# Selective-scan cross block followed by a ternary-quantised gated feed-forward layer

A Trainium2 kernel in raw Bass, and a series of changes to it. Each change is traced through the code, then its result is given.

The kernel projects a context through a short convolution and a selective scan. It gates the scan result with a normalised `x`, adds a residual, and applies a quantised gate/up/down feed-forward layer. `_units` walks 16 scan units of 16 states each and threads feed-forward work for older tiles into numbered slots: `norm` and `gates` for `t1`, `round_h` and the late gates for `t2`, `down_out` for `t3`. `_flush` then finishes the tiles that remain after the last unit, sorting each engine's entries by slot. Tensor does matmuls and transposes into PSUM; Scalar does activations and PSUM copies; Vector does scans, products and statistics; GpSimd does some products and the `pow` steps of `x_rstd` and `h_rstd`; Sync issues the `x`, B-row and output DMAs. The cross-engine order rests on counting semaphores such as `f_hm`, `f_rh`, `f_bn`, `f_xqT` and `f_o`, which are raised on completion and waited for by value.

## The inputs

The reference program's inputs, by name, type and shape:

~~~text
x: float32 [4, 512, 512]
ctx_1024: float32 [4, 512, 256]
g_xattn: float32 [1]
g_ffn: float32 [1]
L0_xattn_in_proj_w: float32 [512, 256]
L0_xattn_conv_w: float32 [512, 1, 4]
L0_xattn_conv_b: float32 [512]
L0_xattn_x_proj_w: float32 [48, 512]
L0_xattn_dt_proj_w: float32 [512, 16]
L0_xattn_dt_proj_b: float32 [512]
L0_xattn_A_log: float32 [512, 16]
L0_xattn_D: float32 [512]
L0_ffn_w_gate: float32 [2048, 512]
L0_ffn_w_up: float32 [2048, 512]
L0_ffn_w_down: float32 [512, 2048]
~~~

## The kernel

This version passes the check below. Parts that the changes do not touch are left out, as marked.

~~~python
from contextlib import ExitStack
import concourse.bass as bass
from concourse import mybir
F32 = mybir.dt.float32
BF16 = mybir.dt.bfloat16
FP8 = mybir.dt.float8e4
ALU = mybir.AluOpType
ACT = mybir.ActivationFunctionType
AX = mybir.AxisListType.X
P = 128
BATCH, L, D = 4, 512, 512
DC = 256
NS = 16
RANK = 16
TAPS = 4
F = 2048
NT = D // P
UNITS = BATCH * NT
KC = DC // P
NPROJ = RANK + 2 * NS
GW = 256
FC = F // GW
FK = F // P
WCH = 2048
NW = D * F // P // WCH
LN_EPS, RMS_EPS, Q_EPS = 1e-5, 1e-6, 1e-5
MAGIC = 1.5 * 2.0 ** 23
CH = 2
NCH = NS // CH
NDB = 4
NPR = 4
DK = 3
DPARTS = -(-FK // DK)
HR = FK // 4
VE, RR, NMR, M2, REC, XS, SS, MSQ, RH, F1, M3, REC2, FAC, MH = range(14)
CS, CC, OSC = (14, 15), (16, 17), (18, 19)
LEAD = 32
class Chain:
    def __init__(self, eng, sem, base, lead=0, apart=None):
        self.eng, self.sem, self.at, self.apart = eng, sem, base + lead, apart
    def do(self, ins):
        ins.then_inc(self.sem, 1)
        self.at = self.at + 1
    def settle(self):
        self.eng.wait_ge(self.sem, self.at)
        if self.apart is not None and not isinstance(self.at, int):
            self.apart(self.eng)
    def step(self, ins):
        self.do(ins)
        self.settle()
def build(nc, x, ctxT, g_x, g_f, w_in, w_conv, b_conv, w_xp, w_dt, b_dt, a_log, d_skip, w_gate, w_up, w_down,
          b_rows, out):
    with ExitStack() as stack:
        def sb(name, shape, dt=F32):
            return stack.enter_context(nc.sbuf_tensor(name, shape, dt))
        def ps(name, shape, dt=F32):
            return stack.enter_context(nc.psum_tensor(name, shape, dt))
        def sem(name):
            return stack.enter_context(nc.semaphore(name))
# ... lines 60 to 95 left out
        def carve(area, at, cols, dt=F32):
            v = area[:, at:at + cols]
            return v if dt == F32 else v.bitcast(dt)
# ... lines 99 to 109 left out
        def h_of(t):
            return h_main if not isinstance(t, int) or t < UNITS - NT or t % 2 else h_late
# ... lines 112 to 144 left out
        S = {n: sem(n) for n in names}
# ... lines 146 to 154 left out
        def alone(eng):
            eng.sem_inc(S["tick"], 1)
        def w(eng, name, value):
            if isinstance(value, int) and value <= 0:
                return
            eng.wait_ge(S[name], value + (LEAD if name in primed else 0))
            if not isinstance(value, int) and eng is nc.gpsimd:
                alone(eng)
        def prime(eng, text):
            for name in text.split():
                eng.sem_inc(S[name], LEAD)
        def chain(eng, name, base):
            return Chain(eng, S[name], base, LEAD if name in primed else 0)
        def inc(ins, name):
            ins.then_inc(S[name], 1)
        def phase1_done(eng):
            w(eng, "k_dt", UNITS)
            w(eng, "c_bst", 16 * BATCH)
        def ternary(m, c):
            return wq_gu[:, c, :, m, :] if m < 2 else wq_dn[:, NT * c:NT * c + NT, :]
        def as_ternary(m, v):
            return v.rearrange("p (c f) -> p c f", f=GW if m < 2 else D)
        def raw(m, c):
            return stage[m][:, c * WCH:(c + 1) * WCH] if isinstance(c, int) else stage[m][:, bass.ds(c * WCH, WCH)]
        abs_out = wq_dn[:, 0:2 * NT, :].rearrange("p k d -> p (k d)").bitcast(BF16)
        W_STEPS = {
# ... lines 181 to 188 left out
        GATE_SLOT = {"pe": {c: 9 + c for c in range(FC)}, "act": {c: 10 + c for c in range(FC - 2)},
                     "dve": {c: 11 + c for c in range(FC - 2)}}
        LATE_GATES = {FC - 2: 0, FC - 1: 0}
        def gate_bank(c):
            return pG[(c + 1) % 2]
        def merged(s, slots, tables):
            steps = {}
            for t in tables:
                for n, fs in t.items():
                    steps.setdefault(n, []).extend(fs)
            if isinstance(s, int):
                for n, fs in W_STEPS.get(s, {}).items():
                    for name, arg in fs:
                        if name in slots:
                            steps.setdefault(n, []).append(lambda f=slots[name], a=arg: f(a))
            return steps
        @block.sync
        def _(sp):
            prime(sp, prime_by["sp"])
            for b in range(BATCH):
                sp.dma_start(ctx_sb[:, :, b, :], ctxT[b].rearrange("(k p) l -> p k l", p=P)).then_inc(S["c_ctx0" if b == 0 else "c_ctx"], 16)
                if b == 0:
                    sp.dma_start(w_in_sb, w_in.rearrange("(k p) e -> p k e", p=P)).then_inc(S["c_small"], 16)
# ... lines 212 to 221 left out
            def store_b(b):
                w(sp, "k_xd", 2 * b + 2)
                sp.dma_start(at(b_rows, b), xd[RANK:RANK + NS, :]).then_inc(S["c_bst"], 16)
            def at(t, b):
                return t[b] if isinstance(b, int) else t[bass.ds(b, 1)].rearrange("a l d -> (a l) d")
            def load_unit(r, k):
                s = NT * r + k
                w(sp, "s_zn", s - 1)
                w(sp, "s_x1", s - 1)
                xb, t, j = at(x, r), k % NT, k % 2
                sp.dma_start(xz[j], xb[t * P:(t + 1) * P, :]).then_inc(S[f"d_xz{j}"], 16)
                sp.dma_start(xr[j].rearrange("p (t c) -> p t c", t=NT),
                             xb[:, t * P:(t + 1) * P].rearrange("(t p) c -> p t c", p=P)).then_inc(S[f"d_xr{j}"], 16)
            def load_b(r):
                for q in range(4):
                    if not (isinstance(r, int) and r == 0):
                        w(sp, "s_dbu", (r * NT - 1) * NCH + 2 * q + 2)
                    sp.dma_start(b_bc[:, 4 * q:4 * q + 4, :], at(b_rows, r)[4 * q:4 * q + 4, :].partition_broadcast(P)).then_inc(S[f"d_bbc{q}"], 16)
            def store(r, k):
                t = NT * r + k
                if isinstance(t, int) and t < 0:
                    return
                while k < 0:
                    r, k = r - 1, k + NT
                w(sp, "f_o", t + 1)
                sp.dma_start(at(out, r)[k * P:(k + 1) * P, :], o_buf[k % 2]).then_inc(S[f"d_out{k % 2}"], 16)
            def span(r):
                for k in range(-1, NT - 1):
                    load_unit(r, k + 1)
                    if k == -1:
                        load_b(r)
                    store(r, k - 6)
# ... lines 254 to 256 left out
            load_b(0)
            w(sp, "k_u", UNITS)
            load_unit(0, 0)
            load_unit(0, 1)
# ... lines 261 to 272 left out
            for j in range(2):
                w(sp, f"d_out{j}", 16 * UNITS // 2)
        @block.tensor
        def _(pe):
# ... lines 277 to 280 left out
            def project(b):
                for t in range(NT):
                    w(pe, "k_tap", 4 * (2 * b + t // 2) - 4)
                    for k in range(KC):
                        mm = pe.matmul(px[t], w_in_sb[:, k, t * P:(t + 1) * P], _row(ctx_sb[:, k, :, :], b),
                                       start=(k == 0), stop=(k == KC - 1))
                    inc(mm, "k_px")
# ... lines 288 to 291 left out
            def w_total(m):
                w(pe, "k_abs", NW * m + NW)
                bank = (pC[:, 0, :], pG[1][:, :], pG[0][:, :])[m]
                inc(pe.matmul(bank[:, 0:NW], ones[:, :], w_sum[:, NW * m:NW * m + NW], start=True, stop=True), "k_ws")
            w_total(0)
            w(pe, "c_w", 7 * 16)
            with pe.Fori(0, BATCH) as b:
# ... lines 299 to 304 left out
                for k in range(NT):
                    mm = pe.transpose(pT[:, k * NPROJ:(k + 1) * NPROJ], xd[0:NPROJ, k * P:(k + 1) * P], ident[0:NPROJ, 0:NPROJ])
                inc(mm, "k_tr")
                for t in range(NT):
# ... lines 309 to 313 left out
            def c_bcast(s, n):
                if n == 0:
                    w(pe, "s_ccur", s + 1)
                w(pe, "s_mul", s * NS + n - 1)
                for k in range(NT):
                    mm = pe.transpose(pC[:, n % 2, k * P:(k + 1) * P], c_cur[:, k, n:n + 1].to_broadcast([P, P]), ident[:, :])
                inc(mm, "s_cb")
            def y_sum(n, src):
                for k in range(NT):
                    mm = pe.matmul(pY[:, k * P:(k + 1) * P], src[:, k * P:(k + 1) * P], ident[:, :], is_transpose=True,
                                   start=(n == 0 and k == 0), stop=(n == NS and k == NT - 1), skip_group_check=True)
                inc(mm, "s_ytr")
            def z_transpose(s, done):
                w(pe, "s_sz", s + 1)
                w(pe, "f_o", done)
                for i, src in enumerate((zt, zn)):
                    for k in range(NT):
                        mm = pe.matmul(pT[:, k * P:(k + 1) * P], src[:, k * P:(k + 1) * P], ident[:, :], is_transpose=True,
                                       start=(i == 0 and k == 0), stop=(i == 1 and k == NT - 1), skip_group_check=True)
                inc(mm, "s_szp")
            def norm(t, j, bank, at, before):
                def xq_tr():
                    w(pe, "f_xm", t + 1)
                    for name, value in before:
                        w(pe, name, value)
                    for k in range(NT):
                        mm = pe.transpose(bank[:, k * P:(k + 1) * P], xn[:, k * P:(k + 1) * P], ident[:, :])
                    inc(mm, "f_xqp")
                return {at: [xq_tr]}
            def gates(t, j, slots, shared):
                def gate_up(c):
                    if c == 0:
                        w(pe, "f_xqT", t + 1)
                    if shared and c < 2:
                        w(pe, "f_hqT", HR * t - 1 + c)
                    w(pe, "f_h", FC * t + c - 1)
                    alone(pe)
                    for k in range(NT):
                        mm = pe.matmul(gate_bank(c)[:, :], xqT[j][:, k, :], wq_gu[:, k, c, :, :].rearrange("p m f -> p (m f)"),
                                       start=(k == 0), stop=(k == NT - 1))
                    inc(mm, "f_gu")
                return {slot: [lambda c=c: gate_up(c)] for c, slot in slots.items()}
            def round_h(t, j, banks, slots, shared):
                def hq_tr(r):
                    w(pe, "f_hm", HR * t + r + 1)
                    if r == 1 and shared:
                        w(pe, "f_xqT", t + 2)
                    w(pe, "f_hqT", HR * t + r - len(banks) + 1)
                    for k in range(4):
                        mm = pe.transpose(banks[r % len(banks)][:, k * P:(k + 1) * P], h_of(t)[:, (4 * r + k) * P:(4 * r + k + 1) * P],
                                          ident[:, :])
                    inc(mm, "f_hqp")
                return _at((slots[r], lambda r=r: hq_tr(r)) for r in range(HR))
            def down_out(t, j, before):
                def down(part):
                    if part == 0:
                        w(pe, "f_hqT", HR * t + HR)
                        w(pe, "f_o", t)
                        for name, value in before:
                            w(pe, name, value)
                        alone(pe)
                    for k in range(part * DK, min(part * DK + DK, FK)):
                        mm = pe.matmul(pT[:, :], hqT[j][:, k, :], wq_dn[:, k, :], start=(k == 0), stop=(k == FK - 1))
                    if part == DPARTS - 1:
                        inc(mm, "f_dn")
                return {part: [lambda part=part: down(part)] for part in range(DPARTS)}
            def unit(s, j, t1, t2, t3):
                tables = [{8: [lambda: z_transpose(s, 0 if t3 is None else t3 + 1)]}]
                if t3 is not None:
                    tables.append(down_out(t3, j, [("s_szT", s)]))
                if t1 is not None:
                    tables.append(norm(t1, j, pG[0], 5, [("f_h", FC * t1)]))
                if t2 is not None:
                    tables.append(round_h(t2, 1 - j, (pG[1], pG[0]), (5, 7, 7, 9), True))
                if t1 is not None:
                    tables.append(gates(t1, j, GATE_SLOT["pe"], True))
                steps = merged(s, {"sum": w_total}, tables)
                for n in range(NS + 1):
                    if n < NS:
                        c_bcast(s, n)
                    if n >= 1:
                        if n == 1:
                            w(pe, "s_y", s)
                        w(pe, "s_mul", s * NS + n)
                        y_sum(n - 1, p_st[(n - 1) % NPR])
                    for f in steps.get(n, []):
                        f()
                w(pe, "s_skip", s + 1)
                y_sum(NS, du_skip)
            _units(pe, unit)
            _flush(lambda t, j: norm(t, j, pT[:, :], 8.2, [("s_szT", UNITS), ("f_o", t - 2)]),
                   lambda t, j: gates(t, j, {c: c for c in range(FC)}, False),
                   lambda t, j: round_h(t, j, [pA[:, 0, :], pA[:, 1, :], pC[:, 0, :], pC[:, 1, :]], (5.6, 6.6, 7.6, 8.6), False),
                   lambda t, j: down_out(t, j, [("s_szT", UNITS), ("f_xqT", min(t + 3, UNITS))]))
        @block.gpsimd
        def _(gp):
            prime(gp, prime_by["gp"])
            inc(gp.memset(ident[:, :], 0.0), "k_const")
            inc(gp.memset(ones[:, :], 1.0), "k_const")
            inc(gp.memset(neg_half[:, :], -0.5), "k_const")
            w(gp, "k_const", 3)
            inc(gp.affine_select(out=ident[:, :], in_=ident[:, :], compare_op=ALU.not_equal, fill=1.0, base=0,
                                 pattern=[[-1, P]], channel_multiplier=1), "k_const")
            w(gp, "k_const", 4)
            inc(gp.tensor_copy(ident_b[:, :], ident[:, :]), "k_const")
            inc(gp.memset(dtl[0:32, :], 1.0), "k_const")
            with gp.Fori(0, BATCH) as b:
                for t in range(NT):
# ... lines 422 to 424 left out
            with gp.Fori(0, BATCH) as b:
                for t in range(NT):
                    i = b * NT + t
                    w(gp, "k_d1", i + 1)
                    inc(gp.tensor_tensor(d_buf[t], _row(dt_all, i), d_buf[t], ALU.subtract), "k_c")
            w(gp, "k_st", 2 * UNITS)
            zc = chain(gp, "k_zs", 0)
            zc.step(gp.tensor_scalar(z_rstd[:, :], z_mv[:, :, 1], LN_EPS, None, ALU.add))
# ... lines 433 to 436 left out
            def residual(s, j):
                w(gp, "s_y", s + 1)
                w(gp, f"d_xr{j}", (s // 2) * 16 + 16)
                inc(gp.tensor_tensor(_row(dt_all, s), szT[:, :], xr[j], ALU.add), "s_x1")
            def z_gate(s):
                w(gp, "s_zt", s + 1)
                inc(gp.tensor_tensor(zt[:, :], zt[:, :], zn[:, :], ALU.mult), "s_sz")
            def x_rstd(t):
                w(gp, "f_bn", 3 * t + 3)
                w(gp, "f_xn", t)
                inc(gp.tensor_tensor(sm[:, RR:RR + 1], sm[:, VE:VE + 1], neg_half[:, 0:1], ALU.pow), "f_rr")
            def h_rstd(t):
                w(gp, "f_mh", 3 * t + 3)
                inc(gp.tensor_tensor(sm[:, RH:RH + 1], sm[:, MSQ:MSQ + 1], neg_half[:, 0:1], ALU.pow), "f_rh")
            def unit(s, j, t1, t2, t3):
                w(gp, "s_dbu", s * NCH - NCH)
                inc(gp.tensor_tensor(du[j], _row(dt_all, s), _row(u2_all, s), ALU.mult), "s_du")
                w(gp, "s_du", s + 1)
                for c in range(NCH):
                    if c % 2 == 0:
                        w(gp, f"d_bbc{c // 2}", (s // NT) * 16 + 16)
                    w(gp, "s_scan", s * NS + CH * (c - NDB) + CH)
                    inc(gp.tensor_tensor(db[c % NDB], du[j].rearrange("p (a l) -> p a l", a=1).to_broadcast([P, CH, L]),
                                         b_bc[:, CH * c:CH * c + CH, :], ALU.mult), "s_dbu")
                    if c == 2 and not (isinstance(s, int) and s == 0):
                        residual(s - 1, 1 - j)
                    if c == 3:
                        if t1 is not None:
                            x_rstd(t1)
                        if t2 is not None:
                            h_rstd(t2)
                        z_gate(s)
            _units(gp, unit)
            residual(UNITS - 1, 1)
            _flush(lambda t, j: {3: [lambda: x_rstd(t)]}, None, lambda t, j: {3.5: [lambda: h_rstd(t)]}, None)
        @block.scalar
        def _(act):
            prime(act, prime_by["act"])
            def w_abs(m, c, chunk, dst):
                inc(act.activation(dst, chunk, ACT.Abs, accum_out=w_sum[:, NW * m + c:NW * m + c + 1] if isinstance(c, int)
                                   else w_sum[:, bass.ds(c + NW * m, 1)], saturate=False), "k_abs")
            def w_scale(m, chunk):
                inc(act.activation(chunk, chunk, ACT.Copy, scale=w_inv[:, m:m + 1], bias=MAGIC), "k_p1")
            w(act, "c_small", 48)
            def conv_starts(b, q):
                for t in (2 * q, 2 * q + 1):
                    i = b * NT + t
                    w(act, "k_px", i + 1)
                    w(act, "k_u", i - 3)
                    inc(act.activation(xc[t], px[t], ACT.Identity, scale=w_cv[:, t, TAPS - 1:TAPS], bias=b_cv[:, t:t + 1]), "k_acc")
                    inc(act.activation(xb[t][:, 1:L], px[t][:, 0:L - 1], ACT.Copy, scale=w_cv[:, t, TAPS - 2:TAPS - 1]), "k_acc")
            def silu_tanhs(b, q):
                for t in (2 * q, 2 * q + 1):
                    w(act, "k_conv", b * NT + t + 1)
                    inc(act.activation(th[t], xc[t], ACT.Tanh, scale=0.5), "k_th")
            def gate_sum(b):
                w(act, "k_abs", b)
                w_abs(0, b, raw(0, b), abs_out)
# ... lines 495 to 506 left out
            with act.Fori(0, BATCH) as b:
                w(act, "k_xdp", b + 1)
                w(act, "c_bst", 16 * b)
                inc(act.activation(xd[0:NPROJ, :], pY[0:NPROJ, :], ACT.Copy, scale=0.5), "k_xd")
                inc(act.activation(dtl[0:RANK, :], pY[0:RANK, :], ACT.Copy, scale=0.5), "k_xd")
                w(act, "k_tr", b + 1)
                inc(act.activation(xdT[:, bass.ds(b, 1), :, :].rearrange("p a t n -> p (a t n)"), pT[:, 0:NT * NPROJ],
                                   ACT.Copy, scale=0.5), "k_xdT")
                w(act, "k_st", NT * b + NT)
                for t in range(NT):
# ... lines 517 to 520 left out
                for t in range(NT):
                    i = b * NT + t
                    w(act, "k_av", i + 1)
                    alone(act)
                    inc(act.activation(_row(dt_all, i), _row(dt_all, i), ACT.Exp, scale=-1.0), "k_e")
                for t in range(NT):
                    i = b * NT + t
                    w(act, "k_e", i + 1)
                    w(act, "k_dt", i - 3)
                    alone(act)
                    inc(act.activation(l_buf[t], _row(dt_all, i), ACT.Ln, bias=1.0), "k_ln")
                w(act, "k_abs", NW + b)
                w_abs(1, b, raw(1, b), abs_out)
# ... lines 534 to 537 left out
            def p1(mc):
                w(act, "k_wm", 3 * mc[0] + 3)
                w(act, "k_ws", mc[0] + 1)
                w_scale(mc[0], raw(*mc))
            def p3(mc):
                w(act, "k_p2", NW * mc[0] + mc[1] + 1)
                inc(act.activation(ternary(*mc), as_ternary(mc[0], raw(*mc)), ACT.Copy, bias=-MAGIC, saturate=False), "k_p3")
            def absolute(mc):
                w(act, "c_g2", 16)
                w(act, "k_abs", NW * mc[0] + mc[1])
                w_abs(mc[0], mc[1], raw(*mc), abs_out)
            def norm(t, j, bank, at):
                def normalise():
                    w(act, "f_nm", t + 1)
                    w(act, "f_xqp", t)
                    inc(act.activation(xn.rearrange("p (a c) -> p a c", a=NT), _tile(x1, t), ACT.Identity, scale=sm[:, RR:RR + 1],
                                       bias=sm[:, NMR:NMR + 1]), "f_xn")
                def scale_x():
                    w(act, "f_xs", 6 * t + 6)
                    inc(act.activation(xn, xn, ACT.Copy, scale=sm[:, XS:XS + 1], bias=MAGIC), "f_xm")
                def copy_xqT():
                    w(act, "f_xqp", t + 1)
                    w(act, "f_gu", FC * (t - 1))
                    inc(act.activation(xqT[j], bank.rearrange("p (k t) -> p k t", t=P), ACT.Copy, bias=-MAGIC), "f_xqT")
                return {at[0]: [normalise], at[1]: [scale_x], at[2]: [copy_xqT]}
            def gates(t, j, slots):
                def gate_tanh(c):
                    w(act, "f_gu", FC * t + c + 1)
                    w(act, "f_h", FC * t + c - 1)
                    inc(act.activation(t_buf[c % 2], gate_bank(c)[:, 0:GW], ACT.Tanh, scale=sm[:, CS[j]:CS[j] + 1]), "f_t")
                return _at((slot, lambda c=c: gate_tanh(c)) for c, slot in slots.items())
            def round_h(t, j, banks, slots):
                h = h_of(t)
                def squares():
                    w(act, "f_h", FC * t + FC)
                    w(act, "f_sq", t)
                    inc(act.activation(sq_out, h, ACT.Square, accum_out=sm[:, SS:SS + 1]), "f_sq")
                def scale_h(r):
                    w(act, "f_hs", 5 * t + 5)
                    quarter = h[:, 4 * r * P:(4 * r + 4) * P]
                    inc(act.activation(quarter, quarter, ACT.Copy, scale=sm[:, FAC:FAC + 1], bias=MAGIC), "f_hm")
                def copy_hqT(r):
                    w(act, "f_hqp", HR * t + r + 1)
                    w(act, "f_dn", t - 1)
                    inc(act.activation(hqT[j][:, 4 * r:4 * r + 4, :], banks[r % len(banks)].rearrange("p (k t) -> p k t", t=P),
                                       ACT.Copy, bias=-MAGIC), "f_hqT")
                rounds = range(HR)
                return _at([(slots[0], squares)] + [(slots[1][r], lambda r=r: scale_h(r)) for r in rounds]
                           + [(slots[2][r], lambda r=r: copy_hqT(r)) for r in rounds])
            def unit(s, j, t1, t2, t3):
                def exponential(n):
                    w(act, "s_scan", s * NS + n - 1)
                    inc(act.activation(pA[:, n % 2, :], _row(dt_all, s), ACT.Exp,
                                       scale=a_neg[:, bass.ds(s, 1), n:n + 1].rearrange("p a n -> p (a n)")), "s_exp")
                def z_norm():
                    w(act, f"d_xz{j}", (s // 2) * 16 + 16)
                    w(act, "s_szp", s)
                    inc(act.activation(zn[:, :], xz[j], ACT.Identity, scale=z_rstd[:, bass.ds(s, 1)],
                                       bias=z_nmr[:, bass.ds(s, 1)]), "s_zn")
                    w(act, "s_zn", s + 1)
                    inc(act.activation(zt[:, :], zn[:, :], ACT.Tanh, scale=0.5), "s_zt")
                def z_copy():
                    w(act, "s_szp", s + 1)
                    w(act, "s_x1", s)
                    inc(act.activation(szT[:, :], pT[:, :], ACT.Copy, scale=tgate[:, 0:1]), "s_szT")
                def skip():
                    w(act, "s_ytr", (NS + 1) * s)
                    inc(act.activation(du_skip, _row(u2_all, s), ACT.Copy, scale=d_half[:, bass.ds(s, 1)]), "s_skip")
                tables = []
                if t2 is not None:
                    tables.append(gates(t2, 1 - j, LATE_GATES))
                tables.append({0: [z_norm], 9: [z_copy], 14: [skip]})
                if t1 is not None:
                    tables.append(norm(t1, j, pG[0], (2, 4, 6)))
                if t2 is not None:
                    tables.append(round_h(t2, 1 - j, (pG[1], pG[0]), (1, (4, 5, 6, 7), (6, 8, 8, 10))))
                if t1 is not None:
                    tables.append(gates(t1, j, GATE_SLOT["act"]))
                steps = merged(s, {"p1": p1, "p3": p3, "abs": absolute}, tables)
                exponential(0)
                w(act, "s_cb", s * NS)
                inc(act.activation(c_cur[:, :, :], xdT[:, bass.ds(s // NT, 1), :, RANK + NS:NPROJ].rearrange("p a t n -> p (a t) n"),
                                   ACT.Copy), "s_ccur")
                for n in range(NS):
                    if n + 1 < NS:
                        exponential(n + 1)
                    for f in steps.get(n, []):
                        f()
            _units(act, unit)
            _flush(lambda t, j: norm(t, j, pT[:, :], (5.2, 7.2, 9)), lambda t, j: gates(t, j, {c: c for c in range(FC)}),
                   lambda t, j: round_h(t, j, [pA[:, 0, :], pA[:, 1, :], pC[:, 0, :], pC[:, 1, :]],
                                          (1.2, (4.5, 5.5, 6.5, 7.5), (6.6, 7.6, 8.6, 9.6))), None,
                   lambda t, j: gates(t, j, LATE_GATES))
        @block.vector
        def _(dve):
            prime(dve, prime_by["dve"])
            w(dve, "c_small", 48)
            def taps(b, q):
                tc = chain(dve, "k_tap", 4 * (2 * b + q))
                for lag in (2, 3):
                    for t in (2 * q, 2 * q + 1):
                        if lag == 2:
                            w(dve, "k_acc", 2 * (b * NT + t) + 2)
                        else:
                            w(dve, "k_tap", 4 * (2 * b + q) + 1 + t % 2)
                        v = xb[t][:, lag:L]
                        tc.do(dve.scalar_tensor_tensor(out=v, in0=px[t][:, 0:L - lag], scalar=w_cv[:, t, TAPS - 1 - lag:TAPS - lag],
                                                       in1=v, op0=ALU.mult, op1=ALU.add))
            def silus(b, q):
                for t in (2 * q, 2 * q + 1):
                    i = b * NT + t
                    w(dve, "k_th", i + 1)
                    inc(dve.scalar_tensor_tensor(out=_row(u2_all, i), in0=th[t], scalar=1.0, in1=xc[t],
                                                 op0=ALU.add, op1=ALU.mult), "k_u")
            _pairs(dve, taps, silus)
            def w_means(m):
                mc = chain(dve, "k_wm", 3 * m)
                w(dve, "k_ws", m + 1)
                bank = (pC[:, 0, :], pG[1][:, :], pG[0][:, :])[m]
                mc.step(dve.tensor_reduce(w_mean[:, m:m + 1], bank[:, 0:NW], AX, ALU.add))
                mc.step(dve.tensor_scalar(w_mean[:, m:m + 1], w_mean[:, m:m + 1], 1.0 / (F * D), Q_EPS, ALU.mult, ALU.max))
                mc.step(dve.reciprocal(w_inv[:, m:m + 1], w_mean[:, m:m + 1]))
                if m == 1:
                    inc(dve.tensor_scalar(k_gate[:, :], w_mean[:, 0:1], 0.5 / 127.0, None, ALU.mult), "k_a")
                    inc(dve.tensor_scalar(k_prod[:, :], w_mean[:, 0:1], 0.5 / 127.0 ** 2, w_mean[:, 1:2], ALU.mult, ALU.mult), "k_a")
                if m == 2:
                    inc(dve.tensor_scalar(k_out[:, :], w_mean[:, 2:3], 1.0 / 127.0, tgate[:, 1:2], ALU.mult, ALU.mult), "k_a")
            def w_clip(chunk):
                inc(dve.tensor_scalar(chunk, chunk, MAGIC - 1.0, MAGIC + 1.0, ALU.max, ALU.min), "k_p2")
            w_means(0)
            w(dve, "k_a", 2)
# ... lines 669 to 672 left out
            for c in range(NW):
                w(dve, "k_p1", c + 1)
                w_clip(raw(0, c))
                w(dve, "k_p2", c + 1)
                inc(dve.tensor_scalar(ternary(0, c), as_ternary(0, raw(0, c)), -MAGIC, None, ALU.add, saturate=False), "k_p3")
            w(dve, "c_x", 16)
            with dve.Fori(0, BATCH) as b:
# ... lines 680 to 691 left out
                for t in range(NT):
# ... lines 693 to 695 left out
                    inc(dve.tensor_tensor(_row(dt_all, i), l_buf[t], d_buf[t], ALU.add), "k_dt")
            w(dve, "k_st", UNITS)
            for i in range(UNITS):
                inc(dve.bn_aggr(z_mv[:, i, :], st_x[:, i, :]), "k_st")
            phase1_done(dve)
            w(dve, "k_a", 3)
            def p2(mc):
                w(dve, "k_p1", NW * mc[0] + mc[1] + 1)
                w_clip(raw(*mc))
            col = lambda i: sm[:, i:i + 1]
            def norm(t, j, at):
                def stats():
                    bc = chain(dve, "f_bn", 3 * t)
                    w(dve, "s_x1", (t // NT) * NT + NT)
                    w(dve, "f_rr", t)
                    bc.step(dve.bn_stats(st6, _tile(x1, t)))
                    alone(dve)
                    bc.step(dve.bn_aggr(mv, st6))
                    bc.do(dve.tensor_scalar(col(VE), mv[:, 1:2], 1.0 + RMS_EPS, RMS_EPS * LN_EPS, ALU.mult, ALU.add))
                def nmr():
                    w(dve, "f_rr", t + 1)
                    inc(dve.tensor_scalar(col(NMR), mv[:, 0:1], -1.0, col(RR), ALU.mult, ALU.mult), "f_nm")
                xc_ = chain(dve, "f_xs", 6 * t)
                cs, cc = col(CS[j]), col(CC[j])
                def x_max():
                    w(dve, "f_xn", t + 1)
                    xc_.do(dve.tensor_reduce(col(M2), xn, AX, ALU.max, apply_absolute_value=True))
                def x_clip():
                    xc_.settle()
                    xc_.do(dve.tensor_scalar(col(M2), col(M2), Q_EPS, None, ALU.max))
                def x_recip():
                    xc_.settle()
                    xc_.do(dve.reciprocal(col(REC), col(M2)))
                    xc_.do(dve.tensor_scalar(cs, col(M2), k_gate[:, :], None, ALU.mult))
                    xc_.do(dve.tensor_scalar(cc, col(M2), k_prod[:, :], col(M2), ALU.mult, ALU.mult))
                def x_scale():
                    xc_.settle()
                    xc_.do(dve.tensor_scalar(col(XS), col(REC), 127.0, None, ALU.mult))
                a, b, c = at
                return {a: [stats], b: [nmr], c: [x_max], c + .02: [x_clip], c + .04: [x_recip], c + .06: [x_scale]}
            def gates(t, j, slots):
                h = h_of(t)
                def gated(c):
                    w(dve, "f_t", FC * t + c + 1)
                    inc(dve.scalar_tensor_tensor(out=t_buf[c % 2], in0=t_buf[c % 2], scalar=1.0, in1=gate_bank(c)[:, 0:GW],
                                                 op0=ALU.add, op1=ALU.mult), "f_a")
                def times_up(c):
                    w(dve, "f_a", FC * t + c + 1)
                    inc(dve.tensor_tensor(h[:, c * GW:(c + 1) * GW], t_buf[c % 2], gate_bank(c)[:, GW:2 * GW], ALU.mult), "f_h")
                return _at([x for c, slot in slots.items() for x in ((slot - .5, lambda c=c: gated(c)), (slot, lambda c=c: times_up(c)))])
            def round_h(t, j, at):
                cc, osc = col(CC[j]), col(OSC[j])
                hc = chain(dve, "f_hs", 5 * t)
                def h_max():
                    w(dve, "f_h", FC * t + FC)
                    inc(dve.tensor_reduce(col(MH), h_of(t), AX, ALU.max, apply_absolute_value=True), "f_mh")
                def mean_sq():
                    mc = chain(dve, "f_mh", 3 * t + 1)
                    w(dve, "f_sq", t + 1)
                    mc.step(dve.tensor_scalar(col(MSQ), col(SS), cc, cc, ALU.mult, ALU.mult))
                    mc.do(dve.tensor_scalar(col(MSQ), col(MSQ), 1.0 / F, RMS_EPS, ALU.mult, ALU.add))
                def h_factor():
                    w(dve, "f_rh", t + 1)
                    hc.do(dve.tensor_scalar(col(F1), cc, col(RH), None, ALU.mult))
                def h_clip():
                    w(dve, "f_mh", 3 * t + 1)
                    hc.settle()
                    hc.do(dve.tensor_scalar(col(M3), col(MH), col(F1), Q_EPS, ALU.mult, ALU.max))
                def h_recip():
                    hc.settle()
                    hc.do(dve.reciprocal(col(REC2), col(M3)))
                    hc.do(dve.tensor_scalar(osc, col(M3), k_out[:, :], None, ALU.mult))
                def h_scale():
                    hc.settle()
                    hc.do(dve.tensor_scalar(col(FAC), col(REC2), 127.0, col(F1), ALU.mult, ALU.mult))
                a, b, c = at
                return {a: [h_max], b: [mean_sq], c + .01: [h_factor], c + .03: [h_clip], c + .05: [h_recip], c + .07: [h_scale]}
            def down_out(t, j):
                def output():
                    w(dve, "f_dn", t + 1)
                    w(dve, f"d_out{j}", (t // 2) * 16)
                    inc(dve.scalar_tensor_tensor(out=o_buf[j].rearrange("p (a c) -> p a c", a=NT),
                                                 in0=pT[:, :].rearrange("p (a c) -> p a c", a=NT), scalar=col(OSC[j]),
                                                 in1=_tile(x1, t), op0=ALU.mult, op1=ALU.add), "f_o")
                return {6: [output]}
            def unit(s, j, t1, t2, t3):
                tables = []
                if t2 is not None:
                    tables.append(gates(t2, 1 - j, LATE_GATES))
                    tables.append(round_h(t2, 1 - j, (1, 2, 3)))
                if t1 is not None:
                    tables.append(norm(t1, j, (0, 1, 3)))
                    tables.append(gates(t1, j, GATE_SLOT["dve"]))
                if t3 is not None:
                    tables.append(down_out(t3, j))
                steps = merged(s, {"mean": w_means, "p2": p2}, tables)
                for n in range(NS + 1):
                    if n < NS:
                        w(dve, "s_exp", s * NS + n + 1)
                        w(dve, "s_dbu", s * NCH + n // CH + 1)
                        w(dve, "s_mul", s * NS + n - 1)
                        inc(dve.tensor_tensor_scan(h_st[n % 2], pA[:, n % 2, :], db[(n // CH) % NDB][:, n % CH, :], 0.0,
                                                   ALU.mult, ALU.add), "s_scan")
                    _run(steps, n - .5, n)
                    if n >= 1:
                        m = n - 1
                        w(dve, "s_scan", s * NS + m + 1)
                        w(dve, "s_cb", s * NS + m + 1)
                        w(dve, "s_ytr", (NS + 1) * s + m - NPR + (0 if m < NPR else 1))
                        inc(dve.tensor_tensor(p_st[m % NPR], h_st[m % 2], pC[:, m % 2, :], ALU.mult), "s_mul")
                    _run(steps, n, n + .5)
                w(dve, "s_ytr", (NS + 1) * (s + 1))
                w(dve, "s_szT", s + 1)
                inc(dve.tensor_tensor(szT[:, :], pY[:, :], szT[:, :], ALU.mult), "s_y")
            _units(dve, unit)
            _flush(lambda t, j: norm(t, j, (2.2, 4.1, 6.2)), lambda t, j: gates(t, j, {c: c + 1 for c in range(FC)}),
                   lambda t, j: round_h(t, j, (1.2, 3.2, 4.2)), down_out, lambda t, j: gates(t, j, LATE_GATES))
def _row(t, s):
    return t[:, bass.ds(s, 1), :].rearrange("p a l -> p (a l)")
def _tile(x1, t):
    return x1[:, bass.ds((t // NT) * NT, NT), bass.ds(t % NT, 1), :].rearrange("p a t c -> p a (t c)")
def _pairs(eng, early, late):
    def body(b, first):
        early(b, 0)
        if not first:
            late(b - 1, 1)
        early(b, 1)
        late(b, 0)
    body(0, True)
    with eng.Fori(1, BATCH) as b:
        body(b, False)
    late(BATCH - 1, 1)
def _units(eng, unit):
    for s in range(NT + 2):
        unit(s, s % 2, s - NT if s >= NT else None, s - NT - 1 if s > NT else None, None)
    with eng.Fori(NT // 2 + 1, UNITS // 2) as p:
        for j in range(2):
            s = 2 * p + j
            unit(s, j, s - NT, s - NT - 1, s - NT - 2)
def _at(pairs):
    table = {}
    for slot, f in pairs:
        table.setdefault(slot, []).append(f)
    return table
def _run(steps, lo, hi):
    for slot in sorted(k for k in steps if lo <= k < hi):
        for f in steps[slot]:
            f()
def _flush(norm, gates, round_h, down_out, late_gates=None):
    def run(parts):
        steps = {}
        for f, t, shift in parts:
            if f is not None and 0 <= t < UNITS:
                for slot, fs in f(t, t % 2).items():
                    steps.setdefault(slot + shift, []).extend(fs)
        _run(steps, -NS, 2 * NS)
    t = UNITS - NT
    run([(late_gates, t - 1, -2), (norm, t, -2), (round_h, t - 1, 0), (gates, t, 8), (down_out, t - 2, 8), (norm, t + 1, 8)])
    for t in range(UNITS - NT + 1, UNITS + 2):
        run([(round_h, t - 1, 0), (gates, t, 0), (down_out, t - 2, 0)] + ([(norm, t + 1, 0)] if t + 1 < UNITS else []))
_OUT = (BATCH, L, D)
def kernel(**inputs):
    import numpy as np
    import concourse.bacc as bacc
    from concourse.bass_utils import run_bass_kernel_spmd
    pre = "L0_xattn_"
    a = {n: np.asarray(v) for n, v in inputs.items()}
    by_partition = lambda v: v.reshape((NT, P) + v.shape[1:]).swapaxes(0, 1)
    arrays = {
        "x": a["x"],
        "ctxT": a["ctx_1024"].transpose(0, 2, 1),
        "g_x": a["g_xattn"],
        "g_f": a["g_ffn"],
        "w_in": a[pre + "in_proj_w"].T,
        "w_conv": by_partition(a[pre + "conv_w"][:, 0, :]),
        "b_conv": by_partition(a[pre + "conv_b"]),
        "w_xp": a[pre + "x_proj_w"].T,
        "w_dt": a[pre + "dt_proj_w"].T,
        "b_dt": a[pre + "dt_proj_b"],
        "a_log": by_partition(a[pre + "A_log"]),
        "d_skip": by_partition(a[pre + "D"]),
        "w_gate": a["L0_ffn_w_gate"].T,
        "w_up": a["L0_ffn_w_up"].T,
        "w_down": a["L0_ffn_w_down"].T,
    }
    arrays = {n: np.ascontiguousarray(v) for n, v in arrays.items()}
    nc = bacc.Bacc("TRN2", target_bir_lowering=False, num_devices=1)
    aps = [nc.dram_tensor(n, v.shape, F32, kind="ExternalInput").ap() for n, v in arrays.items()]
    b_rows = nc.dram_tensor("b_rows", (BATCH, NS, L), F32, kind="Internal").ap()
    out = nc.dram_tensor("out", _OUT, F32, kind="ExternalOutput").ap()
    build(nc, *aps, b_rows, out)
    r = run_bass_kernel_spmd(nc, [arrays], core_ids=[0])
    return r.results[0]["out"]
~~~

## The check

Each version is built for the chip and then run in the instruction-level simulator with its race detector on. The run must end, and the outputs must be finite and agree with the reference within bounds. A version can fail by a data race (a PSUM bank conflict among them), a semaphore race, a deadlock, NaN or inf, wrong values, a read of memory that it has not written, or a refusal by the build. The simulator fills memory that was never written with NaN and refuses most reads of bytes that still belong to an earlier tile.

## Change 1, to the kernel above

~~~diff
--- before.py
+++ after.py
@@ -844,15 +844,14 @@
 def _flush(norm, gates, round_h, down_out, late_gates=None):
     def run(parts):
         steps = {}
-        for f, t, shift in parts:
+        for f, t in parts:
             if f is not None and 0 <= t < UNITS:
                 for slot, fs in f(t, t % 2).items():
-                    steps.setdefault(slot + shift, []).extend(fs)
-        _run(steps, -NS, 2 * NS)
-    t = UNITS - NT
-    run([(late_gates, t - 1, -2), (norm, t, -2), (round_h, t - 1, 0), (gates, t, 8), (down_out, t - 2, 8), (norm, t + 1, 8)])
-    for t in range(UNITS - NT + 1, UNITS + 2):
-        run([(round_h, t - 1, 0), (gates, t, 0), (down_out, t - 2, 0)] + ([(norm, t + 1, 0)] if t + 1 < UNITS else []))
+                    steps.setdefault(slot, []).extend(fs)
+        _run(steps, -1, NS + 1)
+    run([(late_gates, UNITS - NT - 1), (norm, UNITS - NT)])
+    for t in range(UNITS - NT, UNITS + 2):
+        run([(round_h, t - 1), (gates, t), (down_out, t - 2)] + ([(norm, t + 1)] if t + 1 < UNITS else []))
 _OUT = (BATCH, L, D)
 def kernel(**inputs):
     import numpy as np
~~~

The change removes the slot shifts from `_flush`, runs the late gates and first `norm` on their own, and lets the loop start at `UNITS - NT`. Two things are to be checked: whether `_run(steps, -1, NS + 1)` covers every slot that the tables hold, and whether the new order on each engine keeps the waits around `pT`, `f_xqT` and `f_o` free of a cycle.

Vector's `slot - .5` with `LATE_GATES` slot 0 gives the lowest key, -0.5. The highest is 9.6, Scalar's last `copy_hqT`; Tensor ends at 8.6, Vector at 8 and GpSimd at 3.5. `_run` takes keys from -1 up to 17, so none is dropped. The lone first run takes tile 11's late gates and `norm` of 12.

In pass t, `down` of t-2 starts at slot 0 and waits `f_xqT` t+1 (at most 16), raised by `copy_xqT` at slot 9 in an earlier pass. Its `f_o` wait is t-2; for t = 12 that is 10, which unit 15 supplies with tile 9. `xq_tr` of t+1 at 8.2 waits `f_o` t-1, from `output` at 6, which needs `down` part 5 at 5, and `f_xm`, from `scale_x` at 7.2.

`scale_x` needs `x_scale` at 6.26. `hq_tr` at 5.6 to 8.6 follows `scale_h` at 4.5 to 7.5 and precedes `copy_hqT` at 6.6 to 9.6. GpSimd's 3 and 3.5 follow `stats` 2.2 and `mean_sq` 3.2, ahead of `nmr` 4.1. These waits point to smaller slots or an earlier pass, so they close no circle.

Verdict: it passes the check.

Result: the version passed the check.

## Change 2, on top of change 1

~~~diff
--- before.py
+++ after.py
@@ -355,7 +355,8 @@
                 return {slot: [lambda c=c: gate_up(c)] for c, slot in slots.items()}
             def round_h(t, j, banks, slots, shared):
                 def hq_tr(r):
-                    w(pe, "f_hm", HR * t + r + 1)
+                    if r == 0:
+                        w(pe, "f_hm", t + 1)
                     if r == 1 and shared:
                         w(pe, "f_xqT", t + 2)
                     w(pe, "f_hqT", HR * t + r - len(banks) + 1)
@@ -401,9 +402,9 @@
                 w(pe, "s_skip", s + 1)
                 y_sum(NS, du_skip)
             _units(pe, unit)
-            _flush(lambda t, j: norm(t, j, pT[:, :], 8.2, [("s_szT", UNITS), ("f_o", t - 2)]),
+            _flush(lambda t, j: norm(t, j, pT[:, :], 8, [("s_szT", UNITS), ("f_o", t - 2)]),
                    lambda t, j: gates(t, j, {c: c for c in range(FC)}, False),
-                   lambda t, j: round_h(t, j, [pA[:, 0, :], pA[:, 1, :], pC[:, 0, :], pC[:, 1, :]], (5.6, 6.6, 7.6, 8.6), False),
+                   lambda t, j: round_h(t, j, [pA[:, 0, :], pA[:, 1, :], pC[:, 0, :], pC[:, 1, :]], (4, 5, 6, 7), False),
                    lambda t, j: down_out(t, j, [("s_szT", UNITS), ("f_xqT", min(t + 3, UNITS))]))
         @block.gpsimd
         def _(gp):
@@ -572,18 +573,15 @@
                     w(act, "f_h", FC * t + FC)
                     w(act, "f_sq", t)
                     inc(act.activation(sq_out, h, ACT.Square, accum_out=sm[:, SS:SS + 1]), "f_sq")
-                def scale_h(r):
+                def scale_h():
                     w(act, "f_hs", 5 * t + 5)
-                    quarter = h[:, 4 * r * P:(4 * r + 4) * P]
-                    inc(act.activation(quarter, quarter, ACT.Copy, scale=sm[:, FAC:FAC + 1], bias=MAGIC), "f_hm")
+                    inc(act.activation(h, h, ACT.Copy, scale=sm[:, FAC:FAC + 1], bias=MAGIC), "f_hm")
                 def copy_hqT(r):
                     w(act, "f_hqp", HR * t + r + 1)
                     w(act, "f_dn", t - 1)
                     inc(act.activation(hqT[j][:, 4 * r:4 * r + 4, :], banks[r % len(banks)].rearrange("p (k t) -> p k t", t=P),
                                        ACT.Copy, bias=-MAGIC), "f_hqT")
-                rounds = range(HR)
-                return _at([(slots[0], squares)] + [(slots[1][r], lambda r=r: scale_h(r)) for r in rounds]
-                           + [(slots[2][r], lambda r=r: copy_hqT(r)) for r in rounds])
+                return _at([(slots[0], squares), (slots[1], scale_h)] + [(slots[2 + r], lambda r=r: copy_hqT(r)) for r in range(HR)])
             def unit(s, j, t1, t2, t3):
                 def exponential(n):
                     w(act, "s_scan", s * NS + n - 1)
@@ -610,7 +608,7 @@
                 if t1 is not None:
                     tables.append(norm(t1, j, pG[0], (2, 4, 6)))
                 if t2 is not None:
-                    tables.append(round_h(t2, 1 - j, (pG[1], pG[0]), (1, (4, 5, 6, 7), (6, 8, 8, 10))))
+                    tables.append(round_h(t2, 1 - j, (pG[1], pG[0]), (1, 4, 6, 8, 8, 10)))
                 if t1 is not None:
                     tables.append(gates(t1, j, GATE_SLOT["act"]))
                 steps = merged(s, {"p1": p1, "p3": p3, "abs": absolute}, tables)
@@ -624,9 +622,8 @@
                     for f in steps.get(n, []):
                         f()
             _units(act, unit)
-            _flush(lambda t, j: norm(t, j, pT[:, :], (5.2, 7.2, 9)), lambda t, j: gates(t, j, {c: c for c in range(FC)}),
-                   lambda t, j: round_h(t, j, [pA[:, 0, :], pA[:, 1, :], pC[:, 0, :], pC[:, 1, :]],
-                                          (1.2, (4.5, 5.5, 6.5, 7.5), (6.6, 7.6, 8.6, 9.6))), None,
+            _flush(lambda t, j: norm(t, j, pT[:, :], (5, 7, 9)), lambda t, j: gates(t, j, {c: c for c in range(FC)}),
+                   lambda t, j: round_h(t, j, [pA[:, 0, :], pA[:, 1, :], pC[:, 0, :], pC[:, 1, :]], (0, 2, 4, 5, 6, 7)), None,
                    lambda t, j: gates(t, j, LATE_GATES))
         @block.vector
         def _(dve):
@@ -808,8 +805,8 @@
                 w(dve, "s_szT", s + 1)
                 inc(dve.tensor_tensor(szT[:, :], pY[:, :], szT[:, :], ALU.mult), "s_y")
             _units(dve, unit)
-            _flush(lambda t, j: norm(t, j, (2.2, 4.1, 6.2)), lambda t, j: gates(t, j, {c: c + 1 for c in range(FC)}),
-                   lambda t, j: round_h(t, j, (1.2, 3.2, 4.2)), down_out, lambda t, j: gates(t, j, LATE_GATES))
+            _flush(lambda t, j: norm(t, j, (3, 4, 6)), lambda t, j: gates(t, j, {c: c + 1 for c in range(FC)}),
+                   lambda t, j: round_h(t, j, (0, 1, 2)), down_out, lambda t, j: gates(t, j, LATE_GATES))
 def _row(t, s):
     return t[:, bass.ds(s, 1), :].rearrange("p a l -> p (a l)")
 def _tile(x1, t):
~~~

The change scales `h` in one `scale_h` activation per tile and renumbers the flush slots of Tensor, Scalar and Vector. Two things are to be checked: whether every wait on `f_hm` matches one increment per tile, and whether Vector's flush order of `h_factor` and `stats` agrees with GpSimd's order of `x_rstd` and `h_rstd` through `f_rh` and `f_bn`.

`scale_h` issues one activation per tile and adds 1 to `f_hm`. Its waiter, `hq_tr`, asks for `t + 1` at `r == 0`: tile 11 asks for 12, the sum over tiles 0 to 11. The groups for `r` 1 to 3 follow on Tensor's queue, so these counts match.

Vector's flush keys place `mean_sq` at 1, `h_factor` at 2.01 and `stats` at 3. GpSimd's line still holds `x_rstd` at 3 and `h_rstd` at 3.5. In pass t = 12, Vector therefore meets `h_factor` of tile 11 before `stats` of 13, while GpSimd meets `x_rstd` of 13 before `h_rstd` of 11.

At that point `f_rh` is 11 and `f_bn` is 39, three for each of tiles 0 to 12. `h_factor` waits for `f_rh` 12, which only `h_rstd` of 11 can add. GpSimd stands ahead of it in `x_rstd`, waiting for `f_bn` 42. Those three increments belong to `stats` of 13, queued on Vector behind `h_factor`. Neither engine can move; `scale_h` then lacks `f_hs`, and `hq_tr` never sees `f_hm` 12.

Verdict: it deadlocks.

Result: the version deadlocked.

~~~text
DeadlockException: Deadlock detected!
simulate(): machine quiescent with 7 timeline(s) still parked — deadlock:
  Core 0: DVE waits for PL, PL waits for DVE.
  The program has branches, so an instruction said to be still to come may never run.
  Core 0: DVE is stuck at I-7029 (TensorScalarPtr, kernel.py:756): f_rh (Sem178) is 11 and must be >= 12. PL I-3357 (TensorTensor, kernel.py:451) would add 1, but comes 2 instructions after I-3354, where PL is stuck; 4 more instructions would add to it.
  Core 0: PL is stuck at I-3354 (EventSemaphore, just before kernel.py:448): f_bn (Sem164) is 39 and must be >= 42. DVE I-7044 (BNStats, kernel.py:708) would add 1, but comes 9 instructions after I-7029, where DVE is stuck; 8 more instructions would add to it.
[cut]
~~~

## Change 3, on top of change 1

~~~diff
--- before.py
+++ after.py
@@ -355,7 +355,8 @@
                 return {slot: [lambda c=c: gate_up(c)] for c, slot in slots.items()}
             def round_h(t, j, banks, slots, shared):
                 def hq_tr(r):
-                    w(pe, "f_hm", HR * t + r + 1)
+                    if r == 0:
+                        w(pe, "f_hm", t + 1)
                     if r == 1 and shared:
                         w(pe, "f_xqT", t + 2)
                     w(pe, "f_hqT", HR * t + r - len(banks) + 1)
@@ -401,9 +402,9 @@
                 w(pe, "s_skip", s + 1)
                 y_sum(NS, du_skip)
             _units(pe, unit)
-            _flush(lambda t, j: norm(t, j, pT[:, :], 8.2, [("s_szT", UNITS), ("f_o", t - 2)]),
+            _flush(lambda t, j: norm(t, j, pT[:, :], 8, [("s_szT", UNITS), ("f_o", t - 2)]),
                    lambda t, j: gates(t, j, {c: c for c in range(FC)}, False),
-                   lambda t, j: round_h(t, j, [pA[:, 0, :], pA[:, 1, :], pC[:, 0, :], pC[:, 1, :]], (5.6, 6.6, 7.6, 8.6), False),
+                   lambda t, j: round_h(t, j, [pA[:, 0, :], pA[:, 1, :], pC[:, 0, :], pC[:, 1, :]], (4, 5, 6, 7), False),
                    lambda t, j: down_out(t, j, [("s_szT", UNITS), ("f_xqT", min(t + 3, UNITS))]))
         @block.gpsimd
         def _(gp):
@@ -468,7 +469,7 @@
                         z_gate(s)
             _units(gp, unit)
             residual(UNITS - 1, 1)
-            _flush(lambda t, j: {3: [lambda: x_rstd(t)]}, None, lambda t, j: {3.5: [lambda: h_rstd(t)]}, None)
+            _flush(lambda t, j: {4: [lambda: x_rstd(t)]}, None, lambda t, j: {1: [lambda: h_rstd(t)]}, None)
         @block.scalar
         def _(act):
             prime(act, prime_by["act"])
@@ -572,18 +573,15 @@
                     w(act, "f_h", FC * t + FC)
                     w(act, "f_sq", t)
                     inc(act.activation(sq_out, h, ACT.Square, accum_out=sm[:, SS:SS + 1]), "f_sq")
-                def scale_h(r):
+                def scale_h():
                     w(act, "f_hs", 5 * t + 5)
-                    quarter = h[:, 4 * r * P:(4 * r + 4) * P]
-                    inc(act.activation(quarter, quarter, ACT.Copy, scale=sm[:, FAC:FAC + 1], bias=MAGIC), "f_hm")
+                    inc(act.activation(h, h, ACT.Copy, scale=sm[:, FAC:FAC + 1], bias=MAGIC), "f_hm")
                 def copy_hqT(r):
                     w(act, "f_hqp", HR * t + r + 1)
                     w(act, "f_dn", t - 1)
                     inc(act.activation(hqT[j][:, 4 * r:4 * r + 4, :], banks[r % len(banks)].rearrange("p (k t) -> p k t", t=P),
                                        ACT.Copy, bias=-MAGIC), "f_hqT")
-                rounds = range(HR)
-                return _at([(slots[0], squares)] + [(slots[1][r], lambda r=r: scale_h(r)) for r in rounds]
-                           + [(slots[2][r], lambda r=r: copy_hqT(r)) for r in rounds])
+                return _at([(slots[0], squares), (slots[1], scale_h)] + [(slots[2 + r], lambda r=r: copy_hqT(r)) for r in range(HR)])
             def unit(s, j, t1, t2, t3):
                 def exponential(n):
                     w(act, "s_scan", s * NS + n - 1)
@@ -610,7 +608,7 @@
                 if t1 is not None:
                     tables.append(norm(t1, j, pG[0], (2, 4, 6)))
                 if t2 is not None:
-                    tables.append(round_h(t2, 1 - j, (pG[1], pG[0]), (1, (4, 5, 6, 7), (6, 8, 8, 10))))
+                    tables.append(round_h(t2, 1 - j, (pG[1], pG[0]), (1, 4, 6, 8, 8, 10)))
                 if t1 is not None:
                     tables.append(gates(t1, j, GATE_SLOT["act"]))
                 steps = merged(s, {"p1": p1, "p3": p3, "abs": absolute}, tables)
@@ -624,9 +622,8 @@
                     for f in steps.get(n, []):
                         f()
             _units(act, unit)
-            _flush(lambda t, j: norm(t, j, pT[:, :], (5.2, 7.2, 9)), lambda t, j: gates(t, j, {c: c for c in range(FC)}),
-                   lambda t, j: round_h(t, j, [pA[:, 0, :], pA[:, 1, :], pC[:, 0, :], pC[:, 1, :]],
-                                          (1.2, (4.5, 5.5, 6.5, 7.5), (6.6, 7.6, 8.6, 9.6))), None,
+            _flush(lambda t, j: norm(t, j, pT[:, :], (5, 7, 9)), lambda t, j: gates(t, j, {c: c for c in range(FC)}),
+                   lambda t, j: round_h(t, j, [pA[:, 0, :], pA[:, 1, :], pC[:, 0, :], pC[:, 1, :]], (0, 2, 4, 5, 6, 7)), None,
                    lambda t, j: gates(t, j, LATE_GATES))
         @block.vector
         def _(dve):
@@ -808,8 +805,8 @@
                 w(dve, "s_szT", s + 1)
                 inc(dve.tensor_tensor(szT[:, :], pY[:, :], szT[:, :], ALU.mult), "s_y")
             _units(dve, unit)
-            _flush(lambda t, j: norm(t, j, (2.2, 4.1, 6.2)), lambda t, j: gates(t, j, {c: c + 1 for c in range(FC)}),
-                   lambda t, j: round_h(t, j, (1.2, 3.2, 4.2)), down_out, lambda t, j: gates(t, j, LATE_GATES))
+            _flush(lambda t, j: norm(t, j, (3, 4, 6)), lambda t, j: gates(t, j, {c: c + 1 for c in range(FC)}),
+                   lambda t, j: round_h(t, j, (0, 1, 2)), down_out, lambda t, j: gates(t, j, LATE_GATES))
 def _row(t, s):
     return t[:, bass.ds(s, 1), :].rearrange("p a l -> p (a l)")
 def _tile(x1, t):
~~~

The change scales `h` in one `scale_h` activation per tile and renumbers the flush slots on all four compute engines. Two things are to be checked: whether GpSimd's order of `h_rstd` and `x_rstd` fits Vector's order of `mean_sq`, `h_factor`, `stats` and `nmr`, and whether the single `f_hm` wait at `r == 0` covers all four transposes of `h`.

In pass t = 12 Vector runs `mean_sq` of 11 at slot 1, `h_factor` at 2.01, `stats` of 13 at 3 and `nmr` at 4. GpSimd runs `h_rstd` of 11 at 1 and `x_rstd` of 13 at 4. `h_rstd` waits `f_mh` 36: one from `h_max` at 0, two from `mean_sq`, whose `f_sq` comes from `squares` at Scalar's slot 0. That lifts `f_rh` to 12 for `h_factor`. `stats` then lifts `f_bn` to 42, `x_rstd` lifts `f_rr` to 14, and `nmr` passes. The two engines meet the tiles in one order.

`scale_h` covers all 2048 columns of `h`, and the four groups of four 128-column transposes read exactly those. It adds one `f_hm` per tile, matching `t + 1`. Groups 1 to 3 sit behind group 0 on Tensor, at 4 to 7 in the flush and 5, 7, 7, 9 in a unit. The Trainium skill's page "TensorE: Matmul & The Clock Gate" says matmuls start and complete in program order, so no later group starts before that wait. `scale_h` at 2 itself needs `h_scale` at 2.07, which Vector reaches using `squares` and `gate_tanh` 0 and 1 from Scalar, all queued ahead of it.

Verdict: it passes the check.

Result: the version passed the check.
